# A change to a kernel

A Trainium2 kernel in raw Bass. Each change is traced through the code before it is run; then its result is given, and at the end why.

## The inputs

From the reference program:

~~~python
kernel_name = 'mk_perceiver_d2_seqx_r4_f9bd15'
~~~

The reference program's inputs, by name, type and shape:

~~~text
x: float32 [16, 64, 256]
ctx_1024: float32 [16, 256, 256]
L0_xattn_Wv: float32 [256, 256]
L0_xattn_Wk: float32 [256, 256]
L0_xattn_Wq: float32 [256, 256]
L0_xattn_Wo: float32 [256, 256]
L0_xattn_bo: float32 [256]
L0_attn_Wq: float32 [256, 256]
L0_attn_Wk: float32 [256, 256]
L0_attn_Wv: float32 [256, 256]
L0_attn_Wgamma: float32 [256, 16]
L0_attn_Wf1: float32 [256, 16]
L0_attn_Wf2: float32 [16, 256]
L0_attn_Wog1: float32 [256, 16]
L0_attn_Wog2: float32 [16, 256]
L0_attn_norm_w: float32 [256]
L0_attn_Wo: float32 [256, 256]
L0_ffn_wq: float32 [256, 256]
L0_ffn_bq: float32 [256]
L0_ffn_wk: float32 [256, 256]
L0_ffn_bk: float32 [256]
L0_ffn_wv: float32 [256, 256]
L0_ffn_bv: float32 [256]
L0_ffn_wo: float32 [256, 256]
L0_ffn_bo: float32 [256]
L0_ffn_ln1_g: float32 [256]
L0_ffn_ln1_b: float32 [256]
L0_ffn_ln2_g: float32 [256]
L0_ffn_ln2_b: float32 [256]
L0_ffn_wr: float32 [256, 8]
L0_ffn_w1: float32 [8, 256, 1024]
L0_ffn_b1: float32 [8, 1024]
L0_ffn_w2: float32 [8, 1024, 256]
L0_ffn_b2: float32 [8, 256]
L1_xattn_w_proj: float32 [256, 256]
L1_xattn_b_proj: float32 [256]
L1_attn_W_DQ: float32 [256, 64]
L1_attn_W_UQ: float32 [64, 256]
L1_attn_W_QR: float32 [64, 128]
L1_attn_W_DKV: float32 [256, 64]
L1_attn_W_UK: float32 [64, 256]
L1_attn_W_UV: float32 [64, 256]
L1_attn_W_KR: float32 [256, 8]
L1_attn_W_O: float32 [256, 256]
L1_ffn_W_base: float32 [256, 256]
L1_ffn_b_base: float32 [256]
L1_ffn_W_enc: float32 [8, 256, 64]
L1_ffn_b_enc: float32 [8, 64]
L1_ffn_W_dec: float32 [8, 64, 256]
L1_ffn_b_dec: float32 [8, 256]
L1_ffn_W_down: float32 [8, 256, 64]
L1_ffn_b_down: float32 [8, 64]
L1_ffn_W_up: float32 [8, 64, 256]
L1_ffn_b_up: float32 [8, 256]
L1_ffn_connected_idx: int32 [8]
~~~

## The kernel

This version passes the check below. Parts that the changes do not touch are left out, as marked.

~~~python
from contextlib import ExitStack
import concourse.bass as bass
from concourse import mybir
ALU = mybir.AluOpType
ACT = mybir.ActivationFunctionType
F32 = mybir.dt.float32
BF16 = mybir.dt.bfloat16
I32 = mybir.dt.int32
U32 = mybir.dt.uint32
AX = mybir.AxisListType
P = 128
B = 16
T = 64
S = 256
D = 256
H = 16
HD = D // H
KD = D // P
TOK = B * T
NT = TOK // P
HH = H // KD
VA = HD + 1
EPS = 1e-5
ONE = 1
FP32_EPS = 2.0 ** -23
DROPOUT = 0.2
class Scope:
# ... lines 28 to 30 left out
    def __init__(self, nc, stage):
        self.nc, self.stage, self.stack, self.sems = nc, stage, ExitStack(), []
# ... lines 33 to 38 left out
    def sb(self, name, shape, dtype=F32):
        return self.stack.enter_context(self.nc.sbuf_tensor(f"{self.stage}_{name}", shape, dtype))
    def ps(self, name, shape, dtype=F32):
        return self.stack.enter_context(self.nc.psum_tensor(f"{self.stage}_{name}", shape, dtype))
    def sem(self, name):
        self.sems.append(Scope.pool.pop(0))
        return self.sems[-1]
    def gather_sem(self, name):
        return Scope.whole.enter_context(self.nc.semaphore(f"{self.stage}_{name}"))
    def block(self):
        ended, Scope.ended = Scope.ended, []
# ... lines 50 to 56 left out
        for sem in ended:
# ... lines 58 to 60 left out
POOL = 96
def start_semaphores(nc, stack):
    Scope.pool, Scope.ended = [stack.enter_context(nc.semaphore(f"pooled{i}")) for i in range(POOL)], []
    Scope.whole = stack
    for sem in Scope.pool:
        nc.gpsimd.sem_inc(sem, ONE)
class Steps:
    def __init__(self, eng, sem, start=0):
        self.eng, self.sem, self.start, self.n = eng, sem, start, 0
    def link(self, ins):
        ins.then_inc(self.sem, 1)
# ... lines 72 to 78 stand in the diff
        self.std = sc.sb(f"{name}_std", [P, NT])
        self.rstd = sc.sb(f"{name}_rstd", [P, NT])
        self.ring = NT if keep is not None else 4
# ... lines 82 to 88 stand in the diff
    def variances(self, dve, g):
        for t in (2 * g, 2 * g + 1):
            dve.wait_ge(self.moments_ready, ONE + t + 1)
            self.nc.vector.bn_aggr(self.meanvar[:, t, :], self.parts[:, t, :]).then_inc(self.var_ready, 1)
    def roots(self, act, g):
        act.wait_ge(self.var_ready, ONE + 2 * g + 2)
        self.nc.scalar.activation(self.std[:, 2 * g:2 * g + 2], self.meanvar[:, 2 * g:2 * g + 2, 1], ACT.Sqrt, bias=self.eps[:, 0:1]).then_inc(self.std_ready, 1)
    def inverses(self, dve, g):
        dve.wait_ge(self.std_ready, ONE + g + 1)
        self.nc.vector.reciprocal(self.rstd[:, 2 * g:2 * g + 2], self.std[:, 2 * g:2 * g + 2]).then_inc(self.rstd_ready, 1)
    def scale(self, dve, t):
# ... lines 100 to 103 left out
    def turn(self, pe, t):
# ... lines 105 to 110 left out
    def take(self, act, t):
        act.wait_ge(self.turned, ONE + t + 1)
        cols = slice(t * P, (t + 1) * P)
        if self.gain is None:
            ins = self.nc.scalar.activation(self.xnT[:, :, cols], self.turned_ps[t % 2][:, 0:KD, :], ACT.Copy)
# ... lines 116 to 119 left out
def norm_project_stage(nc, stage, src, eps, ident, xnT, jobs=(), N=512, gain=None, shift=None, keep=None):
    per, chunks, RING = N // P, TOK // N, 4
    with Scope(nc, stage) as sc:
        normed = Normed(nc, sc, "x", src, eps, ident, xnT, gain, shift, keep)
# ... lines 124 to 174 left out
def recurrence_projections_stage(nc, stage, X, eps, ident, xnT, W, rows, r, low_f, low_g, gate):
    N = 512
    RING = 4
    same_head = rows["same_head"]
    with Scope(nc, stage) as sc:
        normed = Normed(nc, sc, "x", X, eps, ident, xnT)
# ... lines 181 to 262 left out
                        mm = nc.tensor.matmul(out[:, :], rows["R_Wf2"][:, m * P:(m + 1) * P], low_f[:, cols(c)], start=True, stop=True)
# ... lines 264 to 267 left out
                            mm = nc.tensor.matmul(out[:, i * D:(i + 1) * D], low_g[:, t * P:(t + 1) * P], rows["R_Wog2"][:, :], start=True, stop=True)
# ... lines 269 to 312 left out
        normed = Normed(nc, sc, "g", gated, eps, ident, sc.sb("outT", [P, KD, TOK]), gain)
        h_ps = [sc.ps(f"h_ps{i}", [T, 4, B // 2, HD]) for i in range(3)]
        y_ps = [sc.ps(f"y_ps{i}", [P, 2, D]) for i in range(2)]
        h_mm, h_taken, y_mm, y_added = (sc.sem(n) for n in ("h_mm", "h_taken", "y_mm", "y_added"))
# ... lines 317 to 384 left out
def attention_inputs_stage(nc, stage, X, Y, eps, ident, xnT, gain, shift, wq, bq, wk, bk, wv, bv, ones, par, QT, keys, vblk):
    N = 512
# ... lines 387 to 389 left out
        y_ps = [sc.ps(f"y_ps{j}", [P, 2, D]) for j in range(2)]
        qk_ps = [sc.ps(f"qk_ps{j}", [P, N]) for j in range(4)]
        zeroed, y_mm, y_taken, k_mm, k_taken, q_mm, q_taken = (sc.sem(n) for n in ("zeroed", "y_mm", "y_taken", "k_mm", "k_taken", "q_mm", "q_taken"))
        with sc.block() as block:
            @block.gpsimd
            def _(pool):
                nc.gpsimd.memset(vblk[:, :, :, :], 0.0).then_inc(zeroed, 1)
# ... lines 397 to 486 left out
        RING = 4
# ... lines 488 to 521 left out
        update = sc.ps("update", [P, KD, B, HD])
        cleared, par_ready, v_ready, o_mm, o_taken = (sc.sem(n) for n in ("cleared", "par_ready", "v_ready", "o_mm", "o_taken"))
# ... lines 524 to 651 left out
            def _(pool):
                nc.gpsimd.memset(tile, value).then_inc(filled, 1)
def context_attention_stage(nc, stage, X, QT, par_q, own, ident, ctxT_d, ctx_d, WkT, WvT, WoT, bo, ones):
    NB = 3
    projected = WkT is not None
    with Scope(nc, stage) as sc:
# ... lines 658 to 660 left out
        vals = [sc.sb(f"vals{j}", [P, 2, 2, 8, 32]) for j in range(2)]
# ... lines 662 to 693 left out
        place = {what: u for u, (what, _) in enumerate(uses)}
        def bank(what):
            return w_ps[place[what] % 3]
        with sc.block() as block:
# ... lines 698 to 854 left out
            def _(dve):
# ... lines 856 to 875 left out
                for n in range(B):
# ... lines 877 to 880 left out
                    for r in range(4):
                        if r == 1 and n % 2 == 0 and n > 0:
                            add(n // 2 - 1)
                        if r not in on_act:
# ... lines 885 to 891 stand in the diff
    with Scope(nc, stage) as sc:
        top = sc.sb("top", [P, 4, 8])
        den = [sc.sb(f"den{j}", [P, 4, 8]) for j in range(2)]
        rden = [sc.sb(f"rden{j}", [P, 4, 8]) for j in range(2)]
        shifted = [sc.sb(f"shifted{r}", [P, 8, T]) for r in range(4)]
# ... lines 897 to 913 left out
        with sc.block() as block:
            @block.tensor
            def _(pe):
# ... lines 917 to 963 left out
                for u in range(NU):
# ... lines 965 to 967 left out
                        transposes(u, n)
                    if u >= 1:
# ... lines 970 to 977 stand in the diff
                        nc.gpsimd.tensor_tensor(of_bank(u, r), of_bank(u, r), rden[u % 2][:, r, :].unsqueeze(2).to_broadcast([P, 8, T]), ALU.mult).then_inc(p_ready, 1)
            @block.scalar
            def _(act):
                def exps(u, r):
# ... lines 982 to 984 left out
                    nc.scalar.activation(of_bank(u, r), shifted[r][:, :, :], ACT.Exp, scale=scale).then_inc(exp_done, 1)
# ... lines 986 to 1050 left out
                add(NU - 1)
E = 8
CAP = 256
# ... lines 1054 to 1061 stand in the diff
        chosen = sc.sb("chosen", [P, NT, 2])
# ... lines 1063 to 1127 stand in the diff
                step.link(nc.vector.tensor_tensor(top2[:, :, :], top2[:, :, :], part[:, :].unsqueeze(2).to_broadcast([P, NT, 2]), ALU.mult))
                step.link(nc.vector.tensor_tensor(top2[:, :, :], top2[:, :, :], fits[:, :, :], ALU.mult))
                step.link(nc.vector.tensor_tensor(part[:, :], top2[:, :, 0], top2[:, :, 1], ALU.add))
# ... lines 1131 to 1264 stand in the diff
        y_mm, y_act, y_dve = sc.sem("y_mm"), sc.sem("y_act"), sc.sem("y_dve")
        def take(copy, i, e, done):
            for b in range(2):
                copy(vblk[e * T:(e + 1) * T, 4 * i + b:4 * i + 4:2, :, e * HD:(e + 1) * HD],
                     y_ps[i][b * T:(b + 1) * T, :, :].rearrange("p t (h e d) -> p t h e d", h=HH, e=2)[:, :, :, e, :]).then_inc(done, 1)
        with sc.block() as block:
            @block.tensor
            def _(pe):
                for t in range(NT):
                    nc.tensor.matmul(y_ps[t // 2][:, t % 2, :], srcT[:, t * P:(t + 1) * P], weights[:, :], start=True, stop=True).then_inc(y_mm, 1)
            @block.scalar
            def _(act):
                for i in range(NT // 2):
                    act.wait_ge(y_mm, ONE + 2 * i + 2)
                    take(lambda out, y: nc.scalar.activation(out, y, ACT.Copy), i, 0, y_act)
            @block.vector
            def _(dve):
                for i in range(NT // 2):
                    dve.wait_ge(y_act, ONE + 2 * i + 2)
                    take(nc.vector.tensor_copy, i, 1, y_dve)
# ... lines 1285 to 1291 left out
        dve_step, pool_step, kr_ready = sc.sem("dve_step"), sc.sem("pool_step"), sc.sem("kr_ready")
# ... lines 1293 to 1305 left out
            def _(pool):
                nc.gpsimd.tensor_tensor(batches(KR_swap[:, :]), batches(KR_swap[:, :]), over_positions(sin), ALU.mult).then_inc(pool_step, 1)
                for g in range(G4):
                    nc.gpsimd.tensor_tensor(batches(Q_swap[:, g, :]), batches(Q_swap[:, g, :]), over_positions(sin), ALU.mult).then_inc(pool_step, 1)
NA = 8
R = 64
N2 = NA // 2
def losses_stage(nc, stage, xnT, encT, w_dec, b_dec, loss):
    N = 512
    work = [(n, m, c) for n2 in range(N2) for m in range(KD) for c in range(TOK // N) for n in (2 * n2, 2 * n2 + 1)]
    RING = 4
# ... lines 1317 to 1356 left out
        chosen = sc.sb("chosen", [P, B])
# ... lines 1358 to 1360 left out
        l_mm, dve_step = sc.sem("l_mm"), sc.sem("dve_step")
# ... lines 1362 to 1367 left out
            def _(pe):
                nc.tensor.matmul(l_ps[:, :, :, :], ones[:, :], loss[:, :, :, :], start=True, stop=True).then_inc(l_mm, 1)
# ... lines 1370 to 1395 left out
def adapted_stage(nc, stage, X, xnT, midT, pick_rows, bias, w_base, w_up, ident, outT, out_d):
    N = 512
# ... lines 1398 to 1403 left out
            def _(pool):
                for j in range(N2):
                    mid = midT[:, j, :].rearrange("p (b t) -> p b t", b=B)
                    nc.gpsimd.tensor_tensor(mid, mid, pick_rows[:, j, :].unsqueeze(2).to_broadcast([P, B, T]), ALU.mult).then_inc(picked, 1)
# ... lines 1408 to 1436 left out
def model(nc, d, out):
    with Scope(nc, "all") as sc:
        X = sc.sb("X", [P, NT, D])
        ident = sc.sb("ident", [P, P])
        par4, par16 = (sc.sb(n, [P, 2]) for n in ("par4", "par16"))
        own = sc.sb("own", [P, 2, 2 * HD])
        eps = sc.sb("eps", [P, 1])
        ones = sc.sb("ones", [P, P])
        xnT = sc.sb("xnT", [P, KD, TOK])
        QT = sc.sb("QT", [P, KD, TOK])
        C_WoT = sc.sb("C_WoT", [P, KD, D])
        C_bo = sc.sb("C_bo", [1, D])
        expert_ids = sc.sb("expert_ids", [P, E])
# ... lines 1450 to 1459 stand in the diff
        loaded, cst = (sc.stack.enter_context(nc.semaphore(n)) for n in ("loaded", "cst"))
        start_semaphores(nc, sc.stack)
        with sc.block() as block:
            @block.sync
# ... lines 1464 to 1470 stand in the diff
                for j in range(2):
                    sp.dma_start(w1[j][:, :, :], d["B_w1"][j].rearrange("(k p) f -> p k f", p=P)).then_inc(w_in[j], 16)
                    sp.dma_start(w2[j][:, :, :], d["B_w2"][j].rearrange("(k p) f -> p k f", p=P)).then_inc(w_in[j], 16)
                sp.wait_ge(loaded, n)
            @block.vector
            def _(dve):
                nc.vector.memset(eps[:, :], EPS).then_inc(cst, 1)
                nc.vector.memset(ones[:, :], 1.0).then_inc(cst, 1)
                nc.vector.memset(all_ones[:, :], 1.0).then_inc(cst, 1)
        def dump(X=X):
            stored = sc.sem("stored")
            with sc.block() as block:
                @block.sync
                def _(sp):
                    sp.dma_start(out.rearrange("(t p) d -> p t d", p=P), X[:, :, :]).then_inc(stored, 16)
                    sp.wait_ge(stored, ONE + 16)
# ... lines 1487 to 1501 left out
            return dump()
        with Scope(nc, "ffn") as fs:
            Y = fs.sb("Y", [P, NT, D])
# ... lines 1505 to 1525 stand in the diff
        norm_project_stage(nc, "n7", X, eps, ident, xnT)
        context_attention_stage(nc, "a2", X, xnT, par4, own, ident, d["ctxT"], d["ctx"], None, None, C_WoT, C_bo, ones)
        if STOP == 4:
            return dump()
        with Scope(nc, "mla") as ms:
            def weight(name, shape):
# ... lines 1532 to 1538 left out
            vals = ms.sb("vals", [P, B, HH, 2 * HD])
# ... lines 1540 to 1550 left out
        with Scope(nc, "ada") as fs:
# ... lines 1552 to 1560 left out
            bias = fs.sb("bias", [P, KD, B])
# ... lines 1562 to 1568 left out
STOP = 6
def kernel(**inputs):
# ... lines 1571 to 1575 left out
    a = {
# ... lines 1577 to 1582 left out
        "A_bo": f["L0_xattn_bo"].reshape(1, D),
        "same_head": (p[:, None] // HD == p // HD).astype(np.float32), "head_of": (p[:, None] // HD == np.arange(HH)).astype(np.float32),
        "diag": (p[:, None] % HD == np.arange(HD)).astype(np.float32),
# ... lines 1586 to 1592 stand in the diff
        "B_bv": f["L0_ffn_bv"].reshape(1, D), "B_bo": f["L0_ffn_bo"].reshape(1, D),
        "R_gain": f["L0_attn_norm_w"].reshape(KD, P).T,
        "C_WoT": f["L1_xattn_w_proj"].T, "C_bo": f["L1_xattn_b_proj"].reshape(1, D),
# ... lines 1596 to 1635 left out
~~~

## The check

Each version is built for the chip and then run in the instruction-level simulator with its race detector on. The run must end, and the outputs must be finite and agree with the reference within bounds. A version can fail by a data race, a semaphore race, a deadlock, NaN or inf, wrong values, a read of memory that it has not written, or a refusal by the build. The simulator fills memory that was never written with NaN and refuses most reads of bytes that still belong to an earlier tile.

## Change 1, to the kernel above

~~~diff
--- before.py
+++ after.py
@@ -72,7 +72,7 @@
         self.n += 1
         self.eng.wait_ge(self.sem, ONE + self.start + self.n)
 class Normed:
-    def __init__(self, nc, sc, name, src, eps, ident=None, xnT=None, gain=None, shift=None, keep=None):
+    def __init__(self, nc, sc, name, src, eps, ident=None, xnT=None, gain=None, shift=None, keep=None, turned_ps=None):
         self.nc, self.src, self.eps, self.ident, self.xnT, self.gain, self.shift = nc, src, eps, ident, xnT, gain, shift
         self.parts = sc.sb(f"{name}_parts", [P, NT, 6])
         self.meanvar = sc.sb(f"{name}_meanvar", [P, NT, 2])
@@ -82,7 +82,7 @@
         self.rows = keep if keep is not None else sc.sb(f"{name}_rows", [P, self.ring, D])
         self.moments_ready, self.var_ready, self.std_ready, self.rstd_ready, self.scaled = (sc.sem(f"{name}_{n}") for n in ("moments_ready", "var_ready", "std_ready", "rstd_ready", "scaled"))
         if xnT is not None:
-            self.turned_ps = [sc.ps(f"{name}_turned{j}", [P, 2 * KD, P]) for j in range(2)]
+            self.turned_ps = turned_ps if turned_ps is not None else [sc.ps(f"{name}_turned{j}", [P, 2 * KD, P]) for j in range(2)]
             self.turned, self.taken = sc.sem(f"{name}_turned"), sc.sem(f"{name}_taken")
     def moments(self, dve, t):
         self.nc.vector.bn_stats(self.parts[:, t, :], self.src[:, t, :]).then_inc(self.moments_ready, 1)
@@ -885,7 +885,7 @@
                             take_transposed(n, r)
                 heads(NT - 1)
                 add(NT - 1)
-def batch_attention_stage(nc, stage, X, QT, KT, vblk, ident, WoT, bo, ones, limit=None, scale=1.0):
+def batch_attention_stage(nc, stage, X, QT, KT, vblk, ident, WoT, bo, ones, limit=None, scale=1.0, clear=None):
     NU = NT // 2
     single = limit is not None
     G = 4 if single else KD
@@ -970,8 +970,18 @@
                         output(u - 1)
                     values(u)
                 output(NU - 1)
+            if clear is not None:
+                zeros, rows_d, cleared = clear
+                zeros_ready = sc.sem("zeros_ready")
+                @block.sync
+                def _(sp):
+                    sp.wait_ge(zeros_ready, ONE + 1)
+                    for e in range(E):
+                        sp.dma_start(rows_d[e * CAP:(e + 1) * CAP, :].rearrange("(c p) d -> p c d", p=P), zeros[:, :].rearrange("p (c d) -> p c d", c=CAP // P)).then_inc(cleared, 16)
             @block.gpsimd
             def _(pool):
+                if clear is not None:
+                    nc.gpsimd.memset(zeros[:, :], 0.0).then_inc(zeros_ready, 1)
                 for u in range(NU):
                     for r in range(4):
                         pool.wait_ge(rden_ready, ONE + 4 * u + r + 1)
@@ -1054,8 +1064,17 @@
 FF = 1024
 KF = FF // P
 ROWS = E * CAP
-def routing_stage(nc, stage, hT, wr, upto, all_ones, expert_ids, slot, slot_kept, weight):
+def moe_stage(nc, stage, X, Y, xn, eps, ident, xnT, gain, shift, wr, upto, all_ones, expert_ids, slot, slot_kept, weight, cleared, buf_d, y_d, w1_d, w2_d, w1, w2, w_in, b1, b2):
+    NH = KF // 2
+    RING = 4
     with Scope(nc, stage) as sc:
+        xt_ps = [sc.ps(f"xt_ps{j}", [P, KD, CAP]) for j in range(2)]
+        h_ps = [sc.ps(f"h_ps{j}", [P, 2, CAP]) for j in range(4)]
+        y_ps = [sc.ps(f"y_ps{j}", [P, 2, D]) for j in range(2)]
+        normed = Normed(nc, sc, "x", Y, eps, ident, xnT, gain, shift, xn, turned_ps=[bank[:, :, :].rearrange("p k (c t) -> p (k c) t", t=P) for bank in y_ps])
+        logit_ps = [bank[:, 0, 0:2 * E].rearrange("p (t e) -> p t e", e=E) for bank in h_ps[0:2]]
+        count_ps = [bank[:, 0, 0:4 * E].rearrange("p (t c e) -> p t c e", c=2, e=E) for bank in h_ps[2:4]]
+        total_ps = xt_ps[0][:, 0, 0:E]
         logits = sc.sb("logits", [P, NT, E])
         best = sc.sb("best", [P, NT, 8])
         best_id = sc.sb("best_id", [P, NT, 8], U32)
@@ -1063,65 +1082,83 @@
         onehot = sc.sb("onehot", [P, NT, 2, E])
         onehot16 = sc.sb("onehot16", [P, NT, 2, E], BF16)
         count = sc.sb("count", [P, NT, 2, E])
-        place = sc.sb("place", [P, NT, 2])
-        fits = sc.sb("fits", [P, NT, 2])
-        shifted = sc.sb("shifted", [P, NT, E])
-        expd = sc.sb("expd", [P, NT, E])
+        place, over, row, top2, fits = (sc.sb(n, [P, NT, 2]) for n in ("place", "over", "row", "top2", "fits"))
+        firsts = sc.sb("firsts", [P, NT])
+        shifted, expd = (sc.sb(n, [P, NT, E]) for n in ("shifted", "expd"))
         part = sc.sb("part", [P, NT])
-        top2 = sc.sb("top2", [P, NT, 2])
-        row = sc.sb("row", [P, NT, 2])
-        logit_ps = sc.ps("logit_ps", [P, NT, E])
-        count_ps = sc.ps("count_ps", [P, NT, 2, E])
-        total_ps = sc.ps("total_ps", [P, E])
-        logits_mm, onehot_ready, count_mm, shift_ready, exp_ready, dve_step = (sc.sem(n) for n in ("logits_mm", "onehot_ready", "count_mm", "shift_ready", "exp_ready", "dve_step"))
+        rows = [sc.sb(f"rows{j}", [P, 2, D]) for j in range(2)]
+        rowsT = [sc.sb(f"rowsT{j}", [P, KD, CAP]) for j in range(2)]
+        hidden = [sc.sb(f"hidden{j}", [P, KF, CAP]) for j in range(2)]
+        y = [sc.sb(f"y{j}", [P, 2, D]) for j in range(2)]
+        got = [sc.sb(f"got{i}", [P, D]) for i in range(RING)]
+        got_in = [sc.gather_sem(f"got_in{i}") for i in range(RING)]
+        scattered = sc.gather_sem("scattered")
+        rows_in = [sc.sem(f"rows_in{j}") for j in range(2)]
+        y_out = [sc.sem(f"y_out{j}") for j in range(2)]
+        (logits_mm, logits_read, onehot_ready, count_mm, count_read, chain, kept_ready, shift_ready, exp_ready, x_summed, b2_ready, used) = (sc.sem(n) for n in (
+            "logits_mm", "logits_read", "onehot_ready", "count_mm", "count_read", "chain", "kept_ready", "shift_ready", "exp_ready", "x_summed", "b2_ready", "used"))
+        xt_mm, xt_ready, h_mm, h_ready, y_mm, y_ready = (sc.sem(n) for n in ("xt_mm", "xt_ready", "h_mm", "h_ready", "y_mm", "y_ready"))
+        def expert_rows(d, e, c0, c1):
+            return d.rearrange("(e c p) d -> p (e c) d", p=P, e=E)[:, 2 * e + c0:2 * e + c1, :]
         with sc.block() as block:
-            @block.tensor
-            def _(pe):
-                for t in range(NT):
-                    for k in range(KD):
-                        mm = nc.tensor.matmul(logit_ps[:, t, :], hT[:, k, t * P:(t + 1) * P], wr[:, k, :], start=(k == 0), stop=(k == KD - 1))
-                mm.then_inc(logits_mm, 1)
-                pe.wait_ge(onehot_ready, ONE + 1)
-                for t in range(NT):
-                    for before in range(t + 1):
-                        nc.tensor.matmul(count_ps[:, t, :, :], upto[:, :] if before == t else all_ones[:, :], onehot16[:, before, :, :], start=(before == 0), stop=(before == t))
-                for t in range(NT):
-                    mm = nc.tensor.matmul(total_ps[:, :], all_ones[:, :], onehot16[:, t, 0, :], start=(t == 0), stop=(t == NT - 1))
-                mm.then_inc(count_mm, 1)
-            @block.scalar
-            def _(act):
-                act.wait_ge(shift_ready, ONE + 1)
-                nc.scalar.activation(expd[:, :, :], shifted[:, :, :], ACT.Exp).then_inc(exp_ready, 1)
-                nc.scalar.activation(top2[:, :, :], top2[:, :, :], ACT.Exp).then_inc(exp_ready, 1)
             @block.vector
             def _(dve):
-                step = Steps(dve, dve_step)
-                dve.wait_ge(logits_mm, ONE + 1)
-                step.link(nc.vector.tensor_copy(logits[:, :, :], logit_ps[:, :, :]))
-                for t in range(NT):
-                    ins = nc.vector.max(best[:, t, :], logits[:, t, :])
-                step.link(ins)
-                for t in range(NT):
-                    ins = nc.vector.max_index(best_id[:, t, :], best[:, t, :], logits[:, t, :])
-                step.link(ins)
-                step.link(nc.vector.tensor_copy(chosen[:, :, :], best_id[:, :, 0:2]))
-                step.link(nc.vector.tensor_tensor(onehot[:, :, :, :], chosen[:, :, :].unsqueeze(3).to_broadcast([P, NT, 2, E]),
-                                                  expert_ids[:, :].unsqueeze(1).unsqueeze(1).to_broadcast([P, NT, 2, E]), ALU.is_equal))
-                nc.vector.tensor_copy(onehot16[:, :, :, :], onehot[:, :, :, :]).then_inc(onehot_ready, 1)
-                step.link(nc.vector.tensor_tensor(top2[:, :, :], best[:, :, 0:2], best[:, :, 0:1].to_broadcast([P, NT, 2]), ALU.subtract))
+                step = Steps(dve, chain)
+                def choices(g):
+                    ts = slice(2 * g, 2 * g + 2)
+                    dve.wait_ge(logits_mm, ONE + 2 * g + 2)
+                    nc.vector.tensor_copy(logits[:, ts, :], logit_ps[g % 2]).then_inc(logits_read, 1)
+                    dve.wait_ge(logits_read, ONE + g + 1)
+                    for t in (2 * g, 2 * g + 1):
+                        ins = nc.vector.max(best[:, t, :], logits[:, t, :])
+                    step.link(ins)
+                    for t in (2 * g, 2 * g + 1):
+                        ins = nc.vector.max_index(best_id[:, t, :], best[:, t, :], logits[:, t, :])
+                    step.link(ins)
+                    step.link(nc.vector.tensor_copy(chosen[:, ts, :], best_id[:, ts, 0:2]))
+                    ids = expert_ids[:, :].unsqueeze(1).unsqueeze(1).to_broadcast([P, 2, 2, E])
+                    step.link(nc.vector.tensor_tensor(onehot[:, ts, :, :], chosen[:, ts, :].unsqueeze(3).to_broadcast([P, 2, 2, E]), ids, ALU.is_equal))
+                    nc.vector.tensor_copy(onehot16[:, ts, :, :], onehot[:, ts, :, :]).then_inc(onehot_ready, 1)
+                def rows_of(ts, c):
+                    step.link(nc.vector.scalar_tensor_tensor(row[:, ts, c], chosen[:, ts, c], float(CAP), place[:, ts, c], ALU.mult, ALU.add))
+                    step.link(nc.vector.tensor_scalar(over[:, ts, c], place[:, ts, c], CAP + 0.5, 2.0 * ROWS, ALU.is_gt, ALU.mult))
+                    nc.vector.scalar_tensor_tensor(slot_kept[:, ts, c], row[:, ts, c], -1.0, over[:, ts, c], ALU.add, ALU.add).then_inc(kept_ready, 1)
+                def first_places(g):
+                    ts = slice(2 * g, 2 * g + 2)
+                    dve.wait_ge(count_mm, ONE + g + 1)
+                    nc.vector.tensor_tensor(count[:, ts, :, :], count_ps[g % 2], onehot[:, ts, :, :], ALU.mult).then_inc(count_read, 1)
+                    dve.wait_ge(count_read, ONE + g + 1)
+                    step.link(nc.vector.tensor_reduce(place[:, ts, :], count[:, ts, :, :], AX.X, ALU.add))
+                    rows_of(ts, 0)
+                for g in range(NT // 2 + 1):
+                    if g < NT // 2:
+                        normed.moments(dve, 2 * g)
+                        normed.moments(dve, 2 * g + 1)
+                    if g >= 1:
+                        normed.inverses(dve, g - 1)
+                    if g < NT // 2:
+                        normed.variances(dve, g)
+                    if g >= 1:
+                        normed.scale(dve, 2 * g - 2)
+                        normed.scale(dve, 2 * g - 1)
+                    if g >= 2:
+                        choices(g - 2)
+                    if g >= 3:
+                        first_places(g - 3)
+                choices(3)
+                first_places(2)
+                first_places(3)
+                every = slice(0, NT)
+                dve.wait_ge(count_mm, ONE + NT // 2 + 1)
+                step.link(nc.vector.tensor_tensor(count[:, :, 1, :], onehot[:, :, 1, :], total_ps.unsqueeze(1).to_broadcast([P, NT, E]), ALU.mult))
+                step.link(nc.vector.tensor_reduce(firsts[:, :], count[:, :, 1, :], AX.X, ALU.add))
+                step.link(nc.vector.tensor_tensor(place[:, :, 1], place[:, :, 1], firsts[:, :], ALU.add))
+                rows_of(every, 1)
+                nc.vector.tensor_tensor(top2[:, :, :], best[:, :, 0:2], best[:, :, 0:1].to_broadcast([P, NT, 2]), ALU.subtract).then_inc(shift_ready, 1)
                 nc.vector.tensor_tensor(shifted[:, :, :], logits[:, :, :], best[:, :, 0:1].to_broadcast([P, NT, E]), ALU.subtract).then_inc(shift_ready, 1)
-                dve.wait_ge(count_mm, ONE + 1)
-                step.link(nc.vector.tensor_copy(count[:, :, :, :], count_ps[:, :, :, :]))
-                step.link(nc.vector.tensor_tensor(count[:, :, 1, :], count[:, :, 1, :], total_ps[:, :].unsqueeze(1).to_broadcast([P, NT, E]), ALU.add))
-                step.link(nc.vector.tensor_tensor(count[:, :, :, :], count[:, :, :, :], onehot[:, :, :, :], ALU.mult))
-                step.link(nc.vector.tensor_reduce(place[:, :, :], count[:, :, :, :], AX.X, ALU.add))
                 step.link(nc.vector.tensor_scalar(fits[:, :, :], place[:, :, :], CAP + 0.5, None, ALU.is_lt))
                 step.link(nc.vector.tensor_scalar(place[:, :, :], place[:, :, :], float(CAP), -1.0, ALU.min, ALU.add))
-                step.link(nc.vector.scalar_tensor_tensor(row[:, :, :], chosen[:, :, :], float(CAP), place[:, :, :], ALU.mult, ALU.add))
-                step.link(nc.vector.tensor_copy(slot[:, :, :], row[:, :, :]))
-                step.link(nc.vector.scalar_tensor_tensor(row[:, :, :], fits[:, :, :], -2.0 * ROWS, row[:, :, :], ALU.mult, ALU.add))
-                step.link(nc.vector.tensor_scalar(row[:, :, :], row[:, :, :], 2.0 * ROWS, None, ALU.add))
-                step.link(nc.vector.tensor_copy(slot_kept[:, :, :], row[:, :, :]))
+                step.link(nc.vector.scalar_tensor_tensor(slot[:, :, :], chosen[:, :, :], float(CAP), place[:, :, :], ALU.mult, ALU.add))
                 dve.wait_ge(exp_ready, ONE + 2)
                 step.link(nc.vector.tensor_reduce(part[:, :], expd[:, :, :], AX.X, ALU.add))
                 step.link(nc.vector.reciprocal(part[:, :], part[:, :]))
@@ -1131,134 +1168,181 @@
                 step.link(nc.vector.tensor_scalar(part[:, :], part[:, :], FP32_EPS, None, ALU.max))
                 step.link(nc.vector.reciprocal(part[:, :], part[:, :]))
                 step.link(nc.vector.tensor_tensor(weight[:, :, :], top2[:, :, :], part[:, :].unsqueeze(2).to_broadcast([P, NT, 2]), ALU.mult))
-def scatter_stage(nc, stage, xn, slot_kept, zeros, buf_d):
-    with Scope(nc, stage) as sc:
-        cleared, scattered = sc.sem("cleared"), sc.gather_sem("scattered")
-        with sc.block() as block:
-            @block.sync
-            def _(sp):
+                def hide(e):
+                    if e >= 2:
+                        dve.wait_ge(y_mm, ONE + 2 * (e - 1))
+                    for i in range(NH):
+                        dve.wait_ge(h_mm, ONE + NH * e + i + 1)
+                        for f in range(2):
+                            ins = nc.vector.tensor_scalar(hidden[e % 2][:, 2 * i + f, :], h_ps[i][:, f, :], b1[:, e, 2 * i + f:2 * i + f + 1], 0.0, ALU.add, ALU.max)
+                        ins.then_inc(h_ready, 1)
+                def finish_rows(e):
+                    for c in range(2):
+                        dve.wait_ge(y_mm, ONE + 2 * e + c + 1)
+                        if c == 0 and e == 0:
+                            dve.wait_ge(b2_ready, ONE + 1)
+                        if c == 0 and e >= 2:
+                            dve.wait_ge(y_out[e % 2], ONE + 32 * (e // 2))
+                        nc.vector.scalar_tensor_tensor(y[e % 2][:, c, :], y_ps[e % 2][:, c, :], 1.0 - DROPOUT, b2[:, e, :], ALU.mult, ALU.add).then_inc(y_ready, 1)
+                hide(0)
                 for e in range(E):
-                    sp.dma_start(buf_d[e * CAP:(e + 1) * CAP, :].rearrange("(c p) d -> p c d", p=P), zeros[:, :].rearrange("p (c d) -> p c d", c=CAP // P)).then_inc(cleared, 16)
+                    if e + 1 < E:
+                        hide(e + 1)
+                    finish_rows(e)
+                for n in range(2 * NT):
+                    dve.wait_ge(got_in[n % RING], 16 * (n // RING + 1))
+                    if n == 0:
+                        dve.wait_ge(x_summed, ONE + NT)
+                    else:
+                        dve.wait_ge(used, ONE + n)
+                    nc.vector.scalar_tensor_tensor(X[:, n // 2, :], got[n % RING][:, :], weight[:, n // 2, n % 2:n % 2 + 1], X[:, n // 2, :], ALU.mult, ALU.add).then_inc(used, 1)
             @block.gpsimd
             def _(pool):
-                pool.wait_ge(cleared, ONE + 16 * E)
+                def scatter(t, c):
+                    nc.gpsimd.indirect_dma_start(out=buf_d, out_offset=bass.IndirectOffsetOnAxis(ap=slot_kept[:, t, c:c + 1], axis=0), in_=xn[:, t, :], in_offset=None,
+                                                 bounds_check=ROWS - 1, oob_is_err=False).then_inc(scattered, 16)
+                pool.wait_ge(*cleared)
                 for t in range(NT):
-                    for c in range(2):
-                        nc.gpsimd.indirect_dma_start(out=buf_d, out_offset=bass.IndirectOffsetOnAxis(ap=slot_kept[:, t, c:c + 1], axis=0), in_=xn[:, t, :], in_offset=None,
-                                                     bounds_check=ROWS - 1, oob_is_err=False).then_inc(scattered, 16)
-                pool.wait_ge(scattered, 16 * 2 * NT)
-def experts_stage(nc, stage, w1_d, w2_d, buf_d, y_d, w1, w2, w_in, b1, b2, ones, gain, shift, ident):
-    with Scope(nc, stage) as sc:
-        rows = [sc.sb(f"rows{j}", [P, 2, D]) for j in range(2)]
-        rowsT = [sc.sb(f"rowsT{j}", [P, KD, CAP]) for j in range(2)]
-        hidden = [sc.sb(f"hidden{j}", [P, KF, CAP]) for j in range(2)]
-        y = [sc.sb(f"y{j}", [P, 2, D]) for j in range(2)]
-        xt_ps = [sc.ps(f"xt_ps{j}", [P, KD, CAP]) for j in range(2)]
-        h_ps = [sc.ps(f"h_ps{j}", [P, 2, CAP]) for j in range(4)]
-        y_ps = [sc.ps(f"y_ps{j}", [P, 2, D]) for j in range(2)]
-        rows_in = [sc.sem(f"rows_in{j}") for j in range(2)]
-        y_out = [sc.sem(f"y_out{j}") for j in range(2)]
-        xt_mm, xt_ready, h_mm, h_ready, y_mm, y_ready = (sc.sem(n) for n in ("xt_mm", "xt_ready", "h_mm", "h_ready", "y_mm", "y_ready"))
-        NH = KF // 2
-        with sc.block() as block:
-            @block.sync
-            def _(sp):
-                def load_rows(e2, j):
-                    sp.dma_start(rows[j][:, :, :], buf_d.rearrange("(e c p) d -> p (e c) d", p=P, e=E)[:, bass.ds(e2, 2), :]).then_inc(rows_in[j], 16)
-                load_rows(0, 0)
-                load_rows(2, 1)
-                with sp.Fori(1, E // 2) as two:
-                    for j in range(2):
-                        e = sp.snap(2 * two + j)
-                        e2 = sp.snap(2 * e)
-                        sp.wait_ge(xt_mm, ONE + e - 1)
-                        load_rows(e2, j)
-                        sp.wait_ge(h_mm, ONE + NH * (e - 1))
-                        sp.dma_start(w1[j][:, :, :], w1_d[bass.ds(e, 1), :, :].rearrange("e (k p) f -> p (e k) f", p=P)).then_inc(w_in[j], 16)
-                        sp.wait_ge(y_mm, ONE + e - 1)
-                        sp.dma_start(w2[j][:, :, :], w2_d[bass.ds(e, 1), :, :].rearrange("e (k p) f -> p (e k) f", p=P)).then_inc(w_in[j], 16)
-            @block.tensor
-            def _(pe):
-                with pe.Fori(0, E // 2) as two:
-                    def turn_rows(j):
-                        pe.wait_ge(rows_in[j], ONE + 16 * two + 16)
-                        pe.wait_ge(xt_ready, ONE + 2 * two)
-                        for k in range(KD):
-                            for c in range(2):
-                                mm = nc.tensor.transpose(xt_ps[j][:, k, c * P:(c + 1) * P], rows[j][:, c, k * P:(k + 1) * P], ident[:, :])
-                        mm.then_inc(xt_mm, 1)
-                    def first_layer(j):
-                        pe.wait_ge(w_in[j], 32 * two + 32)
-                        pe.wait_ge(xt_ready, ONE + 2 * two + j + 1)
-                        for i in range(NH):
-                            pe.wait_ge(h_ready, ONE + NH * (2 * two + j))
-                            for f in range(2):
-                                for k in range(KD):
-                                    mm = nc.tensor.matmul(h_ps[i][:, f, :], w1[j][:, k, (2 * i + f) * P:(2 * i + f + 1) * P], rowsT[j][:, k, :], start=(k == 0), stop=(k == KD - 1))
-                            mm.then_inc(h_mm, 1)
-                    def second_layer(j):
-                        pe.wait_ge(h_ready, ONE + NH * (2 * two + j + 1))
-                        pe.wait_ge(y_ready, ONE + 2 * two)
-                        for c in range(2):
-                            for f in range(KF):
-                                nc.tensor.matmul(y_ps[j][:, c, :], hidden[j][:, f, c * P:(c + 1) * P], w2[j][:, f, :], start=(f == 0), stop=False)
-                            mm = nc.tensor.matmul(y_ps[j][:, c, :], ones[0:1, :], b2[0:1, bass.ds(2 * two + j, 1), :], start=False, stop=True)
-                        mm.then_inc(y_mm, 1)
-                    turn_rows(0)
-                    first_layer(0)
-                    turn_rows(1)
-                    second_layer(0)
-                    first_layer(1)
-                    second_layer(1)
-            @block.scalar
-            def _(act):
-                with act.Fori(0, E // 2) as two:
-                    for j in range(2):
-                        act.wait_ge(xt_mm, ONE + 2 * two + j + 1)
-                        act.wait_ge(h_mm, ONE + NH * 2 * two)
-                        for k in range(KD):
-                            ins = nc.scalar.activation(rowsT[j][:, k, :], xt_ps[j][:, k, :], ACT.Identity, scale=gain[:, k:k + 1], bias=shift[:, k:k + 1])
-                        ins.then_inc(xt_ready, 1)
-                    for j in range(2):
-                        act.wait_ge(y_ready, ONE + 2 * two + j + 1)
-                        act.dma_start(y_d.rearrange("(e c p) d -> p (e c) d", p=P, e=E)[:, bass.ds(4 * two + 2 * j, 2), :], y[j][:, :, :]).then_inc(y_out[j], 16)
+                    pool.wait_ge(kept_ready, ONE + t // 2 + 1)
+                    scatter(t, 0)
+                pool.wait_ge(kept_ready, ONE + NT // 2 + 1)
+                for t in range(NT):
+                    scatter(t, 1)
+                nc.gpsimd.tensor_scalar(b2[:, :, :], b2[:, :, :], 1.0 - DROPOUT, None, ALU.mult).then_inc(b2_ready, 1)
+                for t in range(NT):
+                    nc.gpsimd.tensor_tensor(X[:, t, :], X[:, t, :], Y[:, t, :], ALU.add).then_inc(x_summed, 1)
                 for j in range(2):
-                    act.wait_ge(y_out[j], ONE + 16 * (E // 2))
-            @block.vector
-            def _(dve):
-                with dve.Fori(0, E // 2) as two:
-                    for j in range(2):
-                        dve.wait_ge(y_mm, ONE + 2 * two)
-                        for i in range(NH):
-                            dve.wait_ge(h_mm, ONE + NH * (2 * two + j) + i + 1)
-                            for f in range(2):
-                                ins = nc.vector.tensor_scalar(hidden[j][:, 2 * i + f, :], h_ps[i][:, f, :], b1[:, bass.ds(2 * two + j, 1), 2 * i + f], 0.0, ALU.add, ALU.max)
-                            ins.then_inc(h_ready, 1)
-                        dve.wait_ge(y_mm, ONE + 2 * two + j + 1)
-                        dve.wait_ge(y_out[j], ONE + 16 * two)
-                        nc.vector.tensor_scalar(y[j][:, :, :], y_ps[j][:, :, :], 1.0 - DROPOUT, None, ALU.mult).then_inc(y_ready, 1)
-def combine_stage(nc, stage, X, Y, y_d, slot, weight):
-    RING = 4
-    with Scope(nc, stage) as sc:
-        got = [sc.sb(f"got{i}", [P, D]) for i in range(RING)]
-        got_in = [sc.gather_sem(f"got_in{i}") for i in range(RING)]
-        used, dve_step = sc.sem("used"), sc.sem("dve_step")
-        with sc.block() as block:
-            @block.gpsimd
-            def _(pool):
+                    pool.wait_ge(y_out[j], ONE + 32 * (E // 2))
                 for n in range(2 * NT):
                     if n >= RING:
                         pool.wait_ge(used, ONE + n - RING + 1)
                     nc.gpsimd.indirect_dma_start(out=got[n % RING][:, :], out_offset=None, in_=y_d,
                                                  in_offset=bass.IndirectOffsetOnAxis(ap=slot[:, n // 2, n % 2:n % 2 + 1], axis=0)).then_inc(got_in[n % RING], 16)
-            @block.vector
-            def _(dve):
-                step = Steps(dve, dve_step)
-                step.link(nc.vector.tensor_tensor(X[:, :, :], X[:, :, :], Y[:, :, :], ALU.add))
-                for n in range(2 * NT):
-                    dve.wait_ge(got_in[n % RING], 16 * (n // RING + 1))
-                    dve.wait_ge(used, ONE + n)
-                    nc.vector.scalar_tensor_tensor(X[:, n // 2, :], got[n % RING][:, :], weight[:, n // 2, n % 2:n % 2 + 1], X[:, n // 2, :], ALU.mult, ALU.add).then_inc(used, 1)
+            @block.tensor
+            def _(pe):
+                def logits(t):
+                    pe.wait_ge(normed.taken, ONE + t + 1)
+                    if t % 2 == 0 and t >= 4:
+                        pe.wait_ge(logits_read, ONE + t // 2 - 1)
+                    for k in range(KD):
+                        mm = nc.tensor.matmul(logit_ps[t // 2 % 2][:, t % 2, :], xnT[:, k, t * P:(t + 1) * P], wr[:, k, :], start=(k == 0), stop=(k == KD - 1))
+                    mm.then_inc(logits_mm, 1)
+                def counts(g):
+                    pe.wait_ge(onehot_ready, ONE + g + 1)
+                    if g >= 2:
+                        pe.wait_ge(count_read, ONE + g - 1)
+                    for t in (2 * g, 2 * g + 1):
+                        for other in range(t + 1):
+                            mm = nc.tensor.matmul(count_ps[g % 2][:, t % 2, :, :], upto[:, :] if other == t else all_ones[:, :], onehot16[:, other, :, :], start=(other == 0), stop=(other == t))
+                    mm.then_inc(count_mm, 1)
+                def totals():
+                    for t in range(NT):
+                        mm = nc.tensor.matmul(total_ps, all_ones[:, :], onehot16[:, t, 0, :], start=(t == 0), stop=(t == NT - 1))
+                    mm.then_inc(count_mm, 1)
+                def turn_rows(e):
+                    j = e % 2
+                    pe.wait_ge(rows_in[j], ONE + 16 * (e // 2 + 1))
+                    if e >= 2:
+                        pe.wait_ge(xt_ready, ONE + e - 1)
+                    for k in range(KD):
+                        for c in range(2):
+                            mm = nc.tensor.transpose(xt_ps[j][:, k, c * P:(c + 1) * P], rows[j][:, c, k * P:(k + 1) * P], ident[:, :])
+                    mm.then_inc(xt_mm, 1)
+                def first_layer(e):
+                    j = e % 2
+                    pe.wait_ge(w_in[j], 32 * (e // 2) + 16)
+                    pe.wait_ge(xt_ready, ONE + e + 1)
+                    for i in range(NH):
+                        if e >= 1:
+                            pe.wait_ge(h_ready, ONE + NH * (e - 1) + i + 1)
+                        for f in range(2):
+                            for k in range(KD):
+                                mm = nc.tensor.matmul(h_ps[i][:, f, :], w1[j][:, k, (2 * i + f) * P:(2 * i + f + 1) * P], rowsT[j][:, k, :], start=(k == 0), stop=(k == KD - 1))
+                        mm.then_inc(h_mm, 1)
+                def second_layer(e, c):
+                    j = e % 2
+                    if c == 0:
+                        pe.wait_ge(w_in[j], 32 * (e // 2) + 32)
+                        pe.wait_ge(h_ready, ONE + NH * (e + 1))
+                        if e >= 2:
+                            pe.wait_ge(y_ready, ONE + 2 * (e - 1))
+                    for f in range(KF):
+                        mm = nc.tensor.matmul(y_ps[j][:, c, :], hidden[j][:, f, c * P:(c + 1) * P], w2[j][:, f, :], start=(f == 0), stop=(f == KF - 1))
+                    mm.then_inc(y_mm, 1)
+                normed.turn(pe, 0)
+                normed.turn(pe, 1)
+                for t in range(NT):
+                    logits(t)
+                    if t + 2 < NT:
+                        normed.turn(pe, t + 2)
+                    if t >= 3 and t % 2 == 1:
+                        counts(t // 2 - 1)
+                counts(3)
+                totals()
+                turn_rows(0)
+                turn_rows(1)
+                first_layer(0)
+                for e in range(E):
+                    if e + 1 < E:
+                        first_layer(e + 1)
+                    second_layer(e, 0)
+                    if e + 2 < E:
+                        turn_rows(e + 2)
+                    second_layer(e, 1)
+            @block.scalar
+            def _(act):
+                def take_rows(e):
+                    j = e % 2
+                    act.wait_ge(xt_mm, ONE + e + 1)
+                    if e >= 2:
+                        act.wait_ge(h_mm, ONE + NH * (e - 1))
+                    for k in range(KD):
+                        ins = nc.scalar.activation(rowsT[j][:, k, :], xt_ps[j][:, k, :], ACT.Identity, scale=gain[:, k:k + 1], bias=shift[:, k:k + 1])
+                    ins.then_inc(xt_ready, 1)
+                def store_rows(e):
+                    for c in range(2):
+                        act.wait_ge(y_ready, ONE + 2 * e + c + 1)
+                        act.dma_start(expert_rows(y_d, e, c, c + 1), y[e % 2][:, c:c + 1, :]).then_inc(y_out[e % 2], 16)
+                for g in range(NT // 2):
+                    normed.roots(act, g)
+                    if g >= 1:
+                        normed.take(act, 2 * g - 2)
+                        normed.take(act, 2 * g - 1)
+                normed.take(act, NT - 2)
+                normed.take(act, NT - 1)
+                act.wait_ge(shift_ready, ONE + 2)
+                nc.scalar.activation(expd[:, :, :], shifted[:, :, :], ACT.Exp).then_inc(exp_ready, 1)
+                nc.scalar.activation(top2[:, :, :], top2[:, :, :], ACT.Exp).then_inc(exp_ready, 1)
+                take_rows(0)
+                take_rows(1)
+                for e in range(E):
+                    if e + 2 < E:
+                        take_rows(e + 2)
+                    store_rows(e)
+            @block.sync
+            def _(sp):
+                def load_rows(e):
+                    if e >= 2:
+                        sp.wait_ge(xt_mm, ONE + e - 1)
+                    sp.dma_start(rows[e % 2][:, :, :], expert_rows(buf_d, e, 0, 2)).then_inc(rows_in[e % 2], 16)
+                def load_first(e):
+                    sp.wait_ge(h_mm, ONE + NH * (e - 1))
+                    sp.dma_start(w1[e % 2][:, :, :], w1_d[e].rearrange("(k p) f -> p k f", p=P)).then_inc(w_in[e % 2], 16)
+                def load_second(e):
+                    sp.wait_ge(y_mm, ONE + 2 * (e - 1))
+                    sp.dma_start(w2[e % 2][:, :, :], w2_d[e].rearrange("(k p) f -> p k f", p=P)).then_inc(w_in[e % 2], 16)
+                sp.wait_ge(scattered, 16 * 2 * NT)
+                load_rows(0)
+                load_rows(1)
+                load_rows(2)
+                load_first(2)
+                load_rows(3)
+                load_first(3)
+                for e in range(2, E):
+                    load_second(e)
+                    if e + 2 < E:
+                        load_rows(e + 2)
+                        load_first(e + 2)
 def value_blocks_stage(nc, stage, srcT, weights, vblk):
     with Scope(nc, stage) as sc:
         y_ps = [sc.ps(f"y_ps{i}", [P, 2, D]) for i in range(NT // 2)]
@@ -1450,10 +1534,11 @@
         l0 = sc.stack.enter_context(Scope(nc, "l0"))
         names = ["A_WkT", "A_WvT", "A_WqT", "A_WoT", "R_Wq", "R_Wk", "R_Wv", "R_Wg", "R_Wo", "R_Wf1", "R_Wog1", "B_Wq", "B_Wk", "B_Wv", "B_Wo", "B_wr"]
         W = {n: l0.sb(n, [P, KD, d[n].shape[1]]) for n in names}
-        rows = {n: l0.sb(n, list(d[n].shape)) for n in ["A_bo", "R_Wf2", "R_Wog2", "R_gain", "same_head", "head_of", "diag", "B_g1", "B_s1", "B_g2", "B_s2", "B_bq", "B_bk", "B_bv", "B_bo", "B_b2"]}
+        rows = {n: l0.sb(n, list(d[n].shape)) for n in ["A_bo", "R_Wf2", "R_Wog2", "R_gain", "same_head", "head_of", "diag", "B_g1", "B_s1", "B_g2", "B_s2", "B_bq", "B_bk", "B_bv", "B_bo"]}
         upto = l0.sb("upto", [P, P], BF16)
         all_ones = l0.sb("all_ones", [P, P], BF16)
         b1 = l0.sb("b1", [P, E, KF])
+        b2 = l0.sb("b2", [P, E, D])
         w1 = [l0.sb(f"w1_{j}", [P, KD, FF]) for j in range(2)]
         w2 = [l0.sb(f"w2_{j}", [P, KF, D]) for j in range(2)]
         w_in = [sc.stack.enter_context(nc.semaphore(f"w_in{j}")) for j in range(2)]
@@ -1464,7 +1549,8 @@
             def _(sp):
                 n = 0
                 for dst, src in [(X[:, :, :], d["x"].rearrange("(t p) d -> p t d", p=P)), (ident[:, :], d["ident"]), (par4[:, :], d["par4"]), (par16[:, :], d["par16"]), (own[:, :, :], d["own"]), (C_bo[:, :], d["C_bo"]), (C_WoT[:, :, :], d["C_WoT"].rearrange("(k p) n -> p k n", p=P)), (upto[:, :], d["upto"]), (expert_ids[:, :], d["expert_ids"]),
-                                 (b1[:, :, :], d["B_b1"].rearrange("p (e f) -> p e f", e=E))] \
+                                 (b1[:, :, :], d["B_b1"].rearrange("p (e f) -> p e f", e=E)),
+                                 (b2[:, :, :], d["B_b2"].partition_broadcast(P))] \
                         + [(W[k][:, :, :], d[k].rearrange("(k p) n -> p k n", p=P)) for k in names] + [(rows[k][:, :], d[k]) for k in rows]:
                     sp.dma_start(dst, src).then_inc(loaded, 16)
                     n += 16
@@ -1505,21 +1591,18 @@
             keys = fs.sb("keys", [P, KD, B, 2, T])
             vals = fs.sb("vals", [P, B, HH, 2 * HD])
             attention_inputs_stage(nc, "p5", X, Y, eps, ident, xnT, rows["B_g1"], rows["B_s1"], W["B_Wq"], rows["B_bq"], W["B_Wk"], rows["B_bk"], W["B_Wv"], rows["B_bv"], ones, par4, QT, keys, vals)
-            batch_attention_stage(nc, "a1", Y, QT, keys, vals, ident, W["B_Wo"], rows["B_bo"], ones)
-            if STOP == 2.5:
-                return dump(Y)
             xn = fs.sb("xn", [P, NT, D])
             slot, slot_kept = (fs.sb(n, [P, NT, 2], U32) for n in ("slot", "slot_kept"))
             weight = fs.sb("weight", [P, NT, 2])
             buf_d = nc.dram_tensor("expert_rows", (ROWS, D), F32, kind="Internal").ap()
             y_d = nc.dram_tensor("expert_out", (ROWS, D), F32, kind="Internal").ap()
             zeros = fs.sb("zeros", [P, 2 * D])
-            fill_stage(nc, "f6", zeros[:, :], 0.0)
-            norm_project_stage(nc, "n6", Y, eps, ident, xnT, gain=rows["B_g2"], shift=rows["B_s2"], keep=xn)
-            routing_stage(nc, "m1", xnT, W["B_wr"], upto, all_ones, expert_ids, slot, slot_kept, weight)
-            scatter_stage(nc, "m2", xn, slot_kept, zeros, buf_d)
-            experts_stage(nc, "m3", d["B_w1"], d["B_w2"], buf_d, y_d, w1, w2, w_in, b1, rows["B_b2"], ones, rows["B_g2"], rows["B_s2"], ident)
-            combine_stage(nc, "m4", X, Y, y_d, slot, weight)
+            cleared = fs.gather_sem("cleared")
+            batch_attention_stage(nc, "a1", Y, QT, keys, vals, ident, W["B_Wo"], rows["B_bo"], ones, clear=(zeros, buf_d, cleared))
+            if STOP == 2.5:
+                return dump(Y)
+            moe_stage(nc, "m1", X, Y, xn, eps, ident, xnT, rows["B_g2"], rows["B_s2"], W["B_wr"], upto, all_ones, expert_ids, slot, slot_kept, weight, (cleared, 16 * E),
+                      buf_d, y_d, d["B_w1"], d["B_w2"], w1, w2, w_in, b1, b2)
         if STOP == 3:
             return dump()
         l0.stack.close()
@@ -1586,7 +1669,7 @@
         "R_Wq": f["L0_attn_Wq"], "R_Wk": f["L0_attn_Wk"], "R_Wv": f["L0_attn_Wv"], "R_Wg": np.repeat(f["L0_attn_Wgamma"], HD, axis=1), "R_Wo": f["L0_attn_Wo"],
         "R_Wf1": f["L0_attn_Wf1"], "R_Wog1": f["L0_attn_Wog1"], "R_Wf2": f["L0_attn_Wf2"], "R_Wog2": f["L0_attn_Wog2"],
         "upto": np.triu(np.ones((P, P))).astype("bfloat16"), "expert_ids": np.tile(np.arange(E, dtype=np.float32), (P, 1)),
-        "B_wr": f["L0_ffn_wr"], "B_w1": f["L0_ffn_w1"], "B_w2": f["L0_ffn_w2"], "B_b2": f["L0_ffn_b2"].reshape(1, E, D),
+        "B_wr": f["L0_ffn_wr"], "B_w1": f["L0_ffn_w1"], "B_w2": f["L0_ffn_w2"], "B_b2": f["L0_ffn_b2"],
         "B_b1": f["L0_ffn_b1"].reshape(E, KF, P).transpose(2, 0, 1).reshape(P, E * KF),
         "B_Wq": f["L0_ffn_wq"], "B_Wk": f["L0_ffn_wk"], "B_Wv": f["L0_ffn_wv"], "B_Wo": f["L0_ffn_wo"],
         **{"B_" + n: f["L0_ffn_" + o].reshape(KD, P).T for n, o in (("g1", "ln1_g"), ("s1", "ln1_b"), ("g2", "ln2_g"), ("s2", "ln2_b"), ("bq", "bq"), ("bk", "bk"))},
~~~

### Trace

1. Diff, in order.
 - `Normed` takes an optional `turned_ps`.
 - `batch_attention_stage` takes `clear`: a sync block issues eight DMAs of `zeros` into `rows_d` on `cleared`, gpsimd memsets `zeros`, and `zeros_ready` is new.
 - `routing_stage`, `scatter_stage`, `experts_stage` and `combine_stage` merge into `moe_stage`. PSUM is `xt_ps` x2, `h_ps` x4, `y_ps` x2, with turned, logit, count and total views laid over them. The expert loops are unrolled, and the `w_in`, `y_mm`, `y_out` and `y_ready` counts change.
 - `b2` becomes `[P, E, D]`, loaded by a partition broadcast and summed on DVE instead of by a matmul.
 - `model` allocates `xn`, `slot`, `zeros` and others earlier, and `cleared` is a `gather_sem`.
 - `B_b2` loses its leading 1.

2. PSUM views. Each `h_ps`, `xt_ps` and `y_ps` tile is 2*256*4 = 2048 bytes, one bank, so 2+4+2 = 8 banks fill PSUM exactly. The turned view is `p (k c) t` = [128, 4, 128], which equals the old `[P, 2 * KD, P]`. Logits use 16 columns of h_ps[0:2], counts 32 columns of h_ps[2:4], totals 8 columns of xt_ps[0].

3. Can PE overwrite logits or counts under a DVE read? `logits(4)` waits `logits_read` ONE+1, the copy of pair 0; `logits(6)` waits ONE+2. `counts(2)` waits `count_read` ONE+1, `counts(3)` ONE+2. Every reuse of the two-bank ring waits for its earlier reader. Groups in a bank run one after another, so a later `start=True` clears bits only of a finished group.

4. Do the expert tiles meet the views? `turn_rows(0)` writes xt_ps[0] after `rows_in[0]`, which follows `scattered` 256, which follows `kept_ready` ONE+5, which follows the DVE read of `total_ps`. `first_layer(0)` into h_ps waits `xt_ready`, itself behind that chain. `second_layer` into y_ps comes later than every ACT `take`. Ordered.

5. Front-end deadlock? DVE at g=2 runs scale 4 and 5's predecessors (2, 3) and then `choices(0)`, needing logits 0 and 1. Before logits(1), PE does turn(2), which needs scale(2), already issued. ACT's take(1) sits after roots(1), whose variances came at g=1. At g=3, `first_places(0)` needs counts(0), behind turn(5); scale(5) was issued in that trip. At the end, choices(3) needs logits 6 and 7, which precede counts(2). It advances.

6. Routing values. `place` is the sum of count times onehot; choice 1 adds `firsts`, the selected total. `slot_kept` = chosen*256 + place - 1, plus 4096 when place > 256.5, which is above ROWS-1 and dropped as before. `slot` clamps place to 256, then subtracts 1. Each dependent pair is linked through `chain` or, as with `logits_read` and `count_read`, through a semaphore of its own. Same numbers as the old code.

7. Clearing. `cleared` gets 8*16 = 128, and Pool waits 16*E = 128; it is outside the pool, so it has no ONE offset. `zeros` belongs to `fs` and outlives the DMAs. Pool scatters only after that wait.

8. Bias and sum. DVE computes y_ps*0.8 + b2, with b2 scaled by 0.8 on Pool and awaited through `b2_ready`. DVE's X updates begin after `x_summed` ONE+8. `b2` is loaded in the starting DMA list, which `sp.wait_ge(loaded, n)` covers. Good.

9. Space: `b2` costs 8 KiB per partition, the same reservation as the former one-row tile. `moe_stage` adds about 35 KiB over roughly 151 KiB of outer tensors, below about 208 KiB. Batch attention carries about 10 KiB more; its full total is left out.

10. Hidden and y buffers. `hide(2)` waits `y_mm` ONE+2, so expert 0's second layer is done reading hidden[0]. `finish_rows(2)` waits `y_out[0]` ONE+32, both stores of expert 0; no later store can be issued before that. `second_layer(2, 0)` waits `y_ready` ONE+2. Consistent.

11. Weights. Both DMAs of a slot increment one semaphore: `sp.dma_start(w1[e % 2]...).then_inc(w_in[e % 2], 16)` and likewise `w2`. The old wait was `32 * two + 32`, covering both. The new first layer waits `32 * (e // 2) + 16`. Can w2 increments meet that wait?

12. Run e=0. In `model`, SP issues w1[0] and w2[0] back to back on `w_in[0]`; SP waits only `loaded` afterwards. `first_layer(0)` waits `w_in[0]` >= 16. No wait orders w1's increments before w2's: both are issued with no wait between, and each adds 16. The Trainium skill, DMA page, states that completion is not FIFO per issuing engine and that two DMAs in flight on one semaphore can fill a count with the other's engine increments. So 16 can be reached with only part of w1 landed. Long stages lie between, and elapsed time is no ordering, but PE also waits `rows_in[0]`, a later load on the same queue, before `first_layer(0)`.

13. Run e=2. SP: `load_first(2)` after `h_mm` ONE+4, then `load_rows(3)`, `load_first(3)` after `h_mm` ONE+8, then `load_second(2)` after `y_mm` ONE+2. None of these waits for w1's DMA to finish. PE's `first_layer(2)` waits `w_in[0]` >= 48; from 32, the next 16 may come from w1(2) or a mixture of w1(2) and w2(2). Does PE's place prevent it? `first_layer(2)` comes after `second_layer(0, 1)`, which is precisely what releases `load_second(2)`. So both can be in flight at the wait.

14. Also e=2, second layer: it waits `w_in[0]` >= 64, while `load_first(4)` can be issued once `h_mm` reaches ONE+12, after first_layer(2), without waiting for w2(2). The same ambiguity recurs on j=1 and for later experts.

15. Expert deadlock, briefly: load_first(4) needs first_layer(2), which needs w1(2) and rows 2; load_second(3) needs `y_mm` ONE+4, from second_layer(1), whose w2 was preloaded. No cycle appears.

16. Weighing: the views, counts and routing close. The split of the `w_in` wait into +16 and +32 on one semaphore with concurrent DMAs does not, on any schedule's ordering. Unordered reads of w1 follow from it, but the wait that different increments can meet is encountered first. The forecast is a semaphore race; the residual doubt is that a checker might treat the SP queue as in order.

Verdict before the run: it fails with a semaphore race (chance of passing: 17 in 100).

### Result

The version failed with a data race.

~~~text
PsumBankConflict: PSUM bank conflict (core 0): DVE READ(m1_y_ps0) and the earlier PE WRITE(m1_y_ps0) both use PSUM bank 6, partitions 0-31, and nothing orders them: the earlier instruction is PE instruction #2776 and engine DVE is only synchronized with PE instructions through #2764.
Prior Instruction I-8579 :  PE Matmult out=[dt.float32@m1_y_ps0_set+256:[[512, 128], [1, 256]]] in=[dt.float32@l0_w2_0_set+1792:[[2048, 128], [1, 256]], dt.float32@m1_hidden0_set+1920:[[2048, 128], [1, 128]]] start_tensor_calc=False stop_tensor_calc=True tile_size=(128, 128) tile_position=(0, 0)  update:S[pooled41]++1
Current Instruction I-8104 : DVE TensorScalarPtr wait:S[pooled35]>=2 out=[dt.float32@m1_y0_set:[[512, 128], [1, 256]]] in=[dt.float32@m1_y_ps0_set:[[512, 128], [1, 256]], 0.8, dt.float32@l0_b2_set:[[2048, 128], [1, 256]]] op0=AluOpType.mult reverse0=False op1=AluOpType.add reverse1=False apply_transpose=False is_tensor_scalar_addr=False is_scalar_tensor_tensor=True is_tensor_tensor_scan=False negate_second_output=False  update:S[pooled42]++1
~~~

## Trying a fix

The message pairs the DVE read of `m1_y_ps0`, columns 0-255, with the PE write at +256, in one bank. Offset 1920 in `m1_hidden0` is f=7, c=1, so the writer ends `second_layer(0, 1)`. `finish_rows(0)` waits `ONE + 2 * e + c + 1`, which the c=0 group satisfies; the four transposes and eight matmuls that follow account for #2764 to #2776. Disjoint columns do not avoid a bank collision. DVE must wait for both halves; PSUM is full, so separate banks are unavailable, while delaying PE would idle on the first read. The wait in `finish_rows` serves every expert. Separately, steps 13 and 14 show the `w_in` splits counting either DMA; giving w2 its own semaphores retains the early first layer.

~~~diff
--- before.py
+++ after.py
@@ -1179,5 +1179,5 @@
                 def finish_rows(e):
                     for c in range(2):
-                        dve.wait_ge(y_mm, ONE + 2 * e + c + 1)
+                        dve.wait_ge(y_mm, ONE + 2 * e + 2)
                         if c == 0 and e == 0:
                             dve.wait_ge(b2_ready, ONE + 1)
@@ -1251,5 +1251,5 @@
                 def first_layer(e):
                     j = e % 2
-                    pe.wait_ge(w_in[j], 32 * (e // 2) + 16)
+                    pe.wait_ge(w_in[j], 16 * (e // 2) + 16)
                     pe.wait_ge(xt_ready, ONE + e + 1)
                     for i in range(NH):
@@ -1263,5 +1263,5 @@
                     j = e % 2
                     if c == 0:
-                        pe.wait_ge(w_in[j], 32 * (e // 2) + 32)
+                        pe.wait_ge(w_in[2 + j], 16 * (e // 2) + 16)
                         pe.wait_ge(h_ready, ONE + NH * (e + 1))
                         if e >= 2:
@@ -1331,5 +1331,5 @@
                 def load_second(e):
                     sp.wait_ge(y_mm, ONE + 2 * (e - 1))
-                    sp.dma_start(w2[e % 2][:, :, :], w2_d[e].rearrange("(k p) f -> p k f", p=P)).then_inc(w_in[e % 2], 16)
+                    sp.dma_start(w2[e % 2][:, :, :], w2_d[e].rearrange("(k p) f -> p k f", p=P)).then_inc(w_in[2 + e % 2], 16)
                 sp.wait_ge(scattered, 16 * 2 * NT)
                 load_rows(0)
@@ -1542,5 +1542,5 @@
         w1 = [l0.sb(f"w1_{j}", [P, KD, FF]) for j in range(2)]
         w2 = [l0.sb(f"w2_{j}", [P, KF, D]) for j in range(2)]
-        w_in = [sc.stack.enter_context(nc.semaphore(f"w_in{j}")) for j in range(2)]
+        w_in = [sc.stack.enter_context(nc.semaphore(f"w_in{j}")) for j in range(4)]
         loaded, cst = (sc.stack.enter_context(nc.semaphore(n)) for n in ("loaded", "cst"))
         start_semaphores(nc, sc.stack)
@@ -1557,5 +1557,5 @@
                 for j in range(2):
                     sp.dma_start(w1[j][:, :, :], d["B_w1"][j].rearrange("(k p) f -> p k f", p=P)).then_inc(w_in[j], 16)
-                    sp.dma_start(w2[j][:, :, :], d["B_w2"][j].rearrange("(k p) f -> p k f", p=P)).then_inc(w_in[j], 16)
+                    sp.dma_start(w2[j][:, :, :], d["B_w2"][j].rearrange("(k p) f -> p k f", p=P)).then_inc(w_in[2 + j], 16)
                 sp.wait_ge(loaded, n)
             @block.vector
~~~

Both column halves of a `y_ps` bank are now finished before DVE reads, and the bank's next writer already waits for both reads. `second_layer(e, 1)` never needs `finish_rows(e)`, so no cycle appears. Each weight tile has one DMA in flight per semaphore: 16 per expert of its slot. Two more semaphores are likely within the budget. Remaining risk lies in the later gather code and left-out stages, which the stopped run did not reach. Chance of passing: 80 in 100.

The patched version passed the check.

The run confirms that the build, the race detector and the values accept the six edits together; the `w_in` edits were not tested alone, and the patched version was not run on a chip. The patch cures the bank fault, giving up the overlap of DVE's first-half read with the second half's matmuls. "separate banks are unavailable" is false. For every expert before the last, `first_layer(e + 1)` has waited for the reader of `xt_ps[(e + 1) % 2]` before `second_layer(e, 0)`, so that tile could hold one half, provided that `turn_rows(e + 3)`, where there is one, waits for the DVE read. For the last expert `xt_ps[0]` is idle in the same way.

## Why change 1 failed

The rule that decides is on the Trainium skill's PSUM page: two engines may not access one bank and quadrant at once, even at disjoint columns. The simulator applies it as an ordering check. In the kernel before the change, one `y_mm` increment followed both halves, so DVE could not read the bank until PE had finished with it. A chip would be harmed whenever the accesses overlap: the page measures `PSUM_COLLISION` with wrong data in the colliding reads.

The trace in hindsight. Step 10 went wrong. It examined reuse of `hidden`, `y` and `y_ps` across experts and ended "Consistent", without asking about the two `c` halves of one expert. Step 2 had already counted `y_ps` as one bank per tile; set beside the half-0 wait in `finish_rows`, that shows the conflict. Step 8 quoted the read as "y_ps*0.8 + b2" and asked nothing of the bank, and step 16 let the views close. Apart from the fault, step 6's "Same numbers as the old code" is too wide: for a choice past the capacity `slot_kept` was formed from the clamped place and is now formed from the unclamped one. Both values exceed `ROWS - 1`, so both are dropped.

Steps 11 to 14 name a second hazard, which is real on a chip from expert 2 on. The patched version does not have it: w2 counts on `w_in[2 + j]`, from the startup loads on. Whether this check would have reported it is not known, since the bank conflict was reported first and no run kept the shared semaphore after that was cured. Step 16's claim that the wait race "is encountered first" compared it only with the unordered reads of w1.

To carry over. When a change splits one completion count into one per half of a PSUM tile, check whether both halves share a bank and a 32-partition quadrant. If they do, a reader of the first half on another engine must also be ordered with the matmuls into the second.
